# A change to a kernel

A Trainium2 kernel in raw Bass. Each change is traced through the code before it is run; then its result is given, and at the end why.

## The inputs

The reference program's inputs, by name, type and shape:

~~~text
L0_attn_x: float32 [2, 1024, 256]
L0_attn_W_in: float32 [1344, 256]
L0_attn_conv_w: float32 [768, 4]
L0_attn_dt_bias: float32 [64]
L0_attn_A_log: float32 [64]
L0_attn_D: float32 [64]
L0_attn_norm_w: float32 [512]
L0_attn_W_out: float32 [256, 512]
L0_ffn_w_gate: float32 [256, 8]
L0_ffn_w_gate_up: float32 [8, 256, 256]
L0_ffn_w_down: float32 [8, 128, 256]
L0_ffn_w_sh_gate_up: float32 [256, 1024]
L0_ffn_w_sh_down: float32 [512, 256]
L1_attn_w_qkv: float32 [768, 256]
L1_attn_b_qkv: float32 [768]
L1_attn_w_out: float32 [256, 256]
L1_attn_b_out: float32 [256]
L1_ffn_w1: float32 [1024, 256]
L1_ffn_b1: float32 [1024]
L1_ffn_w2: float32 [256, 1024]
L1_ffn_b2: float32 [256]
L2_attn_ln_scale: float32 [256]
L2_attn_ln_bias: float32 [256]
L2_attn_mix_k: float32 [256]
L2_attn_mix_v: float32 [256]
L2_attn_mix_r: float32 [256]
L2_attn_time_first: float32 [256]
L2_attn_time_decay: float32 [256]
L2_attn_Wk: float32 [256, 256]
L2_attn_Wv: float32 [256, 256]
L2_attn_Wr: float32 [256, 256]
L2_attn_Wo: float32 [256, 256]
L2_ffn_wq_gate: int32 [704, 256]
L2_ffn_s_gate: float32 [704]
L2_ffn_wq_up: int32 [704, 256]
L2_ffn_s_up: float32 [704]
L2_ffn_wq_down: int32 [256, 704]
L2_ffn_s_down: float32 [256]
L3_attn_ln1_g: float32 [256]
L3_attn_ln1_b: float32 [256]
L3_attn_ln2_g: float32 [256]
L3_attn_ln2_b: float32 [256]
L3_attn_tm_g: float32 [256]
L3_attn_tm_b: float32 [256]
L3_attn_time_decay: float32 [256]
L3_attn_time_first: float32 [256]
L3_attn_Wk: float32 [256, 256]
L3_attn_Wv: float32 [256, 256]
L3_attn_Wr: float32 [256, 256]
L3_attn_Wo: float32 [256, 256]
L3_attn_bo: float32 [256]
L3_attn_cm_g: float32 [256]
L3_attn_cm_b: float32 [256]
L3_attn_Wck: float32 [256, 1024]
L3_attn_Wcv: float32 [1024, 256]
L3_attn_Wcr: float32 [256, 256]
L3_ffn_router_weight: float32 [8, 256]
L3_ffn_router_bias: float32 [8]
L3_ffn_gate_up_proj: float32 [8, 256, 512]
L3_ffn_gate_up_proj_bias: float32 [8, 512]
L3_ffn_down_proj: float32 [8, 256, 256]
L3_ffn_down_proj_bias: float32 [8, 256]
~~~

## The kernel

This version passes the check below. Parts that the changes do not touch are left out, as marked.

~~~python
from contextlib import ExitStack
import concourse.bass as bass
from concourse import mybir
from concourse.alu_op_type import AluOpType as ALU
F32 = mybir.dt.float32
BF16 = mybir.dt.bfloat16
I32 = mybir.dt.int32
U32 = mybir.dt.uint32
ACT = mybir.ActivationFunctionType
AX = mybir.AxisListType
P = 128
BATCH, SEQ, DIM = 2, 1024, 256
TOKENS = BATCH * SEQ
TILES = TOKENS // P
GROUP = 512
GT = GROUP // P
HALVES = SEQ // GROUP
DK = DIM // P
HID, HEADS, HEAD_P, STATE, CONV_K = 512, 64, 8, 128, 4
# ... lines 20 to 43 left out
Q_BLK = -(-QH // P)
ZERO_POINT = 128.0
# ... lines 46 to 51 stand in the diff
class Event:
    def __init__(self, sem, per, credit=0, base=0):
        self.sem, self.per, self.credit, self.base = sem, per, credit, base
    def grant(self, eng):
        eng.sem_inc(self.sem, self.credit)
    def done(self, trip, n=None):
        n = self.per - 1 if n is None else n
        return self.base + self.credit + trip * self.per + n + 1
    def room(self, trip, n=0):
        return self.base + trip * self.per + n + 1
# ... lines 62 to 65 left out
    def wait_room(self, pe, trip, n):
        pe.wait_ge(self.freed.sem, self.freed.room(trip, n))
    def wait_filled(self, eng, trip, n):
        eng.wait_ge(self.filled.sem, self.filled.done(trip, n))
def spread(ap, axis, n):
    wide = ap.unsqueeze(axis)
    shape = list(wide.shape)
    shape[axis] = n
    return wide.broadcast_to(shape)
def layer0(nc, mem, ctx, io):
    sb, ps, sem = mem.scoped(ctx, "l0")
    BLK = 32
    NB = P // BLK
    PIECES, PH = 4, HEADS // 4
# ... lines 80 to 83 left out
    col, row = mem.col, mem.l0_row
    w, l1, moe = mem.l0, mem.l1, mem.moe
    before = sb("before", [P, 1, P])
    after = sb("after", [P, P])
# ... lines 88 to 93 left out
    xnT = sb("xnT", [P, DK, GROUP])
# ... lines 95 to 118 left out
    turn = sb("turn", [P, NB, BLK])
# ... lines 120 to 129 left out
    slot_f = sb("slot_f", [P, TOP_K, TILES])
    slot_u, share = mem.slot_u, mem.share
# ... lines 132 to 135 left out
    fill = flat[:, 0:P].rearrange("p (e t) -> p e t", e=N_EXP)
# ... lines 137 to 142 left out
    lg, rank, chosen, first = [t.rearrange("p (t e) -> p t e", e=N_EXP) for t in tables[0:4]]
    prior = tables[4]
    count, upto, restart = [t.rearrange("p (e t) -> p e t", e=N_EXP) for t in tables[5:8]]
    xn = xa[:, 0:GT, :]
    got = [xa[:, i, :] for i in range(TOP_K * GT)]
    xg = [xa[:, 8 + i, :] for i in range(3)]
# ... lines 149 to 154 left out
    STEPS = MOE_TILES + 3
    FIRST, LAST = (0, 3), (GROUPS - 1, 1)
    places = [(g, c, k) for g in range(GROUPS) for c in range(NCH) for k in range(PIECES)
              if FIRST <= (g, c) < LAST]
    places = sorted(places + [places[3 * i + 2] for i in range(STEPS - len(places))])
    assert len(places) == STEPS
    steps_at = {}
    for f, place in enumerate(places):
# ... lines 163 to 205 left out
    jobs = Jobs(mem, banks, 1, order)
# ... lines 207 to 249 left out
    ranked = Event(sem("l0_ranked"), 1)
# ... lines 251 to 257 left out
    slots_in, slots_out = mem.slots_in, mem.slots_out
# ... lines 259 to 345 left out
        def mm(out, lhsT, rhs, start=True, stop=True, **kw):
            return nc.tensor.matmul(out, lhsT, rhs, start=start, stop=stop, **kw)
# ... lines 348 to 426 left out
                    last = nc.tensor.transpose(jobs.bank(("tx", f))[:, k * P:(k + 1) * P],
                                               xg[f % 3][:, k * P:(k + 1) * P], ident[:, :])
# ... lines 429 to 678 left out
                nc.scalar.activation(oe[i % 2], jobs.bank(("dn", i))[:, 0:DIM], ACT.Copy).then_inc(oe_ready.sem, 1)
# ... lines 680 to 842 left out
        def scatter(t):
            if t == 0:
                pool.wait_ge(moe.slots_ready, 1)
                pool.wait_ge(cleared, 16 * CLEARS)
            for i in range(TOP_K):
                nc.gpsimd.indirect_dma_start(slots_in, bass.IndirectOffsetOnAxis(slot_u[:, i, t:t + 1], 0),
                                             xa[:, t, :], None).then_inc(moe.scattered, 16)
# ... lines 850 to 1262 left out
        self.banks, self.place = banks, {}
# ... lines 1264 to 1276 left out
    def bank(self, job):
        return self.banks[:, self.place[job][0], :]
    def wait_room(self, pe, trip, job):
        b, n = self.place[job]
        pe.wait_ge(self.freed[b].sem, self.freed[b].room(trip, n))
    def fill(self, last, job):
        last.then_inc(self.filled[self.place[job][0]].sem, 1)
    def wait_filled(self, eng, trip, job):
        b, n = self.place[job]
        eng.wait_ge(self.filled[b].sem, self.filled[b].done(trip, n))
    def free(self, last, job):
        last.then_inc(self.freed[self.place[job][0]].sem, 1)
# ... lines 1289 to 1306 left out
    sb, ps, sem = mem.scoped(ctx, "l1")
    x, ident, ones, col, row, w = mem.x, mem.ident, mem.ones, mem.col, mem.row, mem.l1
# ... lines 1309 to 1311 left out
    xn = mem.xa[:, 0:GT, :]
    xnT = sb("xnT", [P, DK, SEQ])
# ... lines 1314 to 1347 left out
    jobs = Jobs(mem, banks, BATCH, order)
# ... lines 1349 to 1370 left out
        def mm(out, lhsT, rhs, start=True, stop=True):
            return nc.tensor.matmul(out, lhsT, rhs, start=start, stop=stop)
# ... lines 1373 to 1379 left out
                        last = nc.tensor.transpose(jobs.bank(("xnT", hf, k))[:, t * P:(t + 1) * P],
                                                   xn[:, t, k * P:(k + 1) * P], ident[:, :])
# ... lines 1382 to 1453 left out
                nc.scalar.activation(xnT[:, 1, half], jobs.bank(("xnT", hf, 1)), ACT.Copy).then_inc(xnT_act.sem, 1)
# ... lines 1455 to 1495 left out
        def power(n):
            pool.wait_ge(moments_ready.sem, moments_ready.done(0, n))
            tiles = slice(n * GT, (n + 1) * GT)
            nc.gpsimd.tensor_tensor(rstd[:, tiles], moments[:, tiles, 1], mem.neg_half[:, tiles], ALU.pow).then_inc(
                rstd_ready.sem, 1)
# ... lines 1501 to 1584 left out
                nc.vector.tensor_copy(xnT[:, 0, hf * GROUP:(hf + 1) * GROUP], jobs.bank(("xnT", hf, 0))).then_inc(xnT_dve.sem, 1)
# ... lines 1586 to 1661 left out
def layer2(nc, mem, ctx, io):
    sb, ps, sem = mem.scoped(ctx, "l2")
    x, ident, ones, col, row, w = mem.x, mem.ident, mem.ones, mem.col, mem.row, mem.l2
    groups = BATCH * HALVES
    stats = sb("stats", [P, TILES, 6])
    xn, moments, above, rstd, rstd2 = [mem.third.xn, mem.third.moments, mem.third.above, mem.third.rstd, mem.third.rstd2]
    xnT = sb("xnT", [P, DK, GROUP])
# ... lines 1669 to 1699 left out
    jobs = Jobs(mem, banks, 1, [(n, i % 8) for i, n in enumerate(names)])
# ... lines 1701 to 1728 left out
        def mm(out, lhsT, rhs, start=True, stop=True):
            return nc.tensor.matmul(out, lhsT, rhs, start=start, stop=stop)
# ... lines 1731 to 1825 left out
            nc.scalar.activation(xnT[:, 1, :], jobs.bank(("xnT", g, 1)), ACT.Copy).then_inc(xT_act.sem, 1)
# ... lines 1827 to 1892 left out
    def _(dve):
# ... lines 1894 to 1924 left out
            nc.vector.tensor_copy(xnT[:, 0, :], jobs.bank(("xnT", g, 0))).then_inc(xT_dve.sem, 1)
# ... lines 1926 to 2016 left out
        def gated(g):
# ... lines 2018 to 2064 left out
        last = groups - 1
# ... lines 2066 to 2075 left out
            jobs.free(nc.vector.tensor_tensor(xt, xt, jobs.bank(("last", t))[:, 0:DIM], ALU.add), ("last", t))
# ... lines 2077 to 2081 left out
CM_BLK = 8
GROUPS = TOKENS // GROUP
TOP_K = 2
MOE_TILES = (TOP_K * TOKENS - N_EXP) // P + N_EXP
def moe_slot(i):
    steps = []
    if i < MOE_TILES:
# ... lines 2089 to 2094 stand in the diff
        steps.append(("dn", i - 2))
    if i < MOE_TILES:
        steps.append(("act", i))
    return steps
def layer3(nc, mem, ctx, io, out):
    sb, ps, sem = mem.scoped(ctx, "l3")
    x, ident, ones, col, row, w = mem.x, mem.ident, mem.ones, mem.col, mem.row, mem.l3
# ... lines 2102 to 2104 left out
    xn = mem.xa
    tmp = mem.third.xn
    xnT = sb("xnT", [P, DK, GROUP])
    xlT = sb("xlT", [P, DK, 1 + GROUP])
    mixT = sb("mixT", [P, DK, GROUP])
# ... lines 2110 to 2113 left out
    xcT = sb("xcT", [P, DK, 1 + GROUP])
    rc = sb("rc", [P, GT, DIM])
    lmax = sb("lmax", [P, TILES])
    moments_x, above, rstd_x, rstd_l = mem.next.moments, mem.next.above, mem.next.rstd, mem.next.rstd_l
    pairs = TILES * N_EXP * N_EXP
# ... lines 2119 to 2124 stand in the diff
    keep = sb("keep", [P, DK])
    kcT = mem.region_c[:, 0:CM_BLK * GROUP].rearrange("p (a n) -> p a n", a=CM_BLK)
    rT = mem.region_c[:, CM_BLK * GROUP:CM_BLK * GROUP + DK * SEQ].rearrange("p (a n) -> p a n", a=DK)
    lg = sb("lg", [P, TILES, N_EXP])
    rank = sb("rank", [P, TILES, N_EXP])
# ... lines 2130 to 2132 left out
    prior = early[:, 0:P]
# ... lines 2134 to 2138 left out
    slot_f = sb("slot_f", [P, TOP_K, TILES])
    slot_u = sb("slot_u", [P, TOP_K, TILES], U32)
# ... lines 2141 to 2143 left out
    xg = [dead[:, 0, :], dead[:, 1, :], dead[:, 2, :]]
    xgT = [dead[:, 3, :].rearrange("p (k t) -> p k t", k=DK), w.spare[:, 0, :].rearrange("p (k t) -> p k t", k=DK)]
    oe = [w.spare[:, 1, :], w.spare[:, 2, :]]
    hT = [mem.region_c[:, CM_BLK * GROUP + DK * SEQ:CM_BLK * GROUP + DK * SEQ + DIM].rearrange("p (k t) -> p k t", k=DK),
# ... lines 2148 to 2151 left out
    bias_f = sb("bias_f", [P, 48])
# ... lines 2153 to 2160 stand in the diff
    flat = xnT[:, :, :].rearrange("p a n -> p (a n)").rearrange("p (a d) -> p a d", d=DIM)
    got = [flat[:, i, :] for i in range(4)] + [dead[:, i, :] for i in range(4)]
    PAIRS = len(got) // TOP_K
    bias_d = nc.dram_tensor("l3_bias_rows", (3, N_EXP * DIM), BF16).ap()
# ... lines 2165 to 2186 stand in the diff
            names += [("xnT", n, k) for k in range(DK)]
        elif step == "route":
# ... lines 2189 to 2194 stand in the diff
            names += [("v", n, k) for k in range(DK)] + [("r", n, k) for k in range(DK)]
        elif step in ("tx", "gu", "dn"):
            names += [(step, n)]
        elif step == "time_row":
            names += [("time_row", n)]
        elif step == "turn":
            names += [("to", n, t) for t in range(GT // 2)]
# ... lines 2202 to 2208 stand in the diff
    measured = {"mx": "nx", "mm": "nm", "turn": "turn", "nc": "nc"}
    norm_steps = [(measured[step], n) for step, n in PLAN if step in measured]
    norm_at = {step: i for i, step in enumerate(norm_steps)}
    moments_ready = Event(mem.moments_ready, len(norm_steps), base=3 * (TILES // GT))
    rstd_ready = Event(mem.rstd_ready, len(norm_steps), base=3 * (TILES // GT))
    normed = [(step, n) for step, n in PLAN if step in ("nx", "nm", "nc")]
    normed_at = {step: i for i, step in enumerate(normed)}
    normed_ready = Event(sem("l3_normed_ready"), len(normed))
# ... lines 2217 to 2221 left out
    ranked = Event(sem("l3_ranked"), GROUPS)
# ... lines 2223 to 2225 left out
    owner_ready = sem("l3_owner_ready")
# ... lines 2227 to 2234 stand in the diff
    hT_ready = Event(moe.hT_ready, MOE_TILES, base=MOE_TILES)
    oe_ready = Event(moe.oe_ready, MOE_TILES, base=MOE_TILES)
    added = Event(moe.added, TILES, base=TILES)
    out_written = sem("out_written")
    vmix_ready = Event(sem("l3_vmix_ready"), BATCH)
# ... lines 2240 to 2258 stand in the diff
            for i in range(GU_AHEAD * n, min(GU_AHEAD * (n + 1), MOE_TILES)):
                e = sp.value_load(owner[0:1, i:i + 1], min_val=0, max_val=N_EXP - 1)
                sp.dma_start(w.gate_up[:, i % (2 * GU_AHEAD), :], io["l3_gate_up"][bass.ds(e * P, P), :]).then_inc(
                    moe.gu_landed[n % 2], 16)
# ... lines 2263 to 2277 stand in the diff
                sp.dma_start(mem.slots_out[n * P:(n + 1) * P, :], oe[n % 2]).then_inc(moe.oe_out[n % 2], 16)
# ... lines 2279 to 2284 left out
    def _(pe):
        def mm(out, lhsT, rhs, start=True, stop=True):
            return nc.tensor.matmul(out, lhsT, rhs, start=start, stop=stop)
# ... lines 2288 to 2294 left out
        def turn_x(g):
            if g == GROUPS - 1:
                pe.wait_ge(normed_ready.sem, normed_ready.done(0, normed_at["nx", g]))
            turn_all("xnT", g, xn, g * GT)
        def route(g):
            pe.wait_ge(turned_0.sem, turned_0.done(0, turned_at["turn_x", g]))
            pe.wait_ge(turned_1.sem, turned_1.done(0, turned_at["turn_x", g]))
            jobs.wait_room(pe, 0, ("route", g))
# ... lines 2303 to 2306 left out
            jobs.fill(last, ("route", g))
        def dispatch(_):
            pe.wait_ge(consts_ready, 1)
            pe.wait_ge(ranked.sem, 1)
            jobs.wait_room(pe, 0, "counts")
# ... lines 2312 to 2319 stand in the diff
                                           ident[:, :])
            jobs.fill(last, ("tx", i))
        expert = {}
        def gu(i):
# ... lines 2324 to 2326 left out
            jobs.wait_room(pe, 0, ("gu", i))
# ... lines 2328 to 2335 left out
        def dn(i):
# ... lines 2337 to 2339 left out
            jobs.wait_room(pe, 0, ("dn", i))
# ... lines 2341 to 2347 left out
        def turn_l(g):
            pe.wait_ge(normed_ready.sem, normed_ready.done(0, normed_at["nm", g]))
            turn_all("xl", g, tmp, 0)
        def mix(g):
            pe.wait_ge(turned_0.sem, turned_0.done(0, turned_at["turn_l", g]))
            pe.wait_ge(turned_1.sem, turned_1.done(0, turned_at["turn_l", g]))
# ... lines 2354 to 2362 left out
        def time_row(b):
            pe.wait_ge(vmix_ready.sem, vmix_ready.done(0, b))
            jobs.wait_room(pe, 0, ("time_row", b))
# ... lines 2366 to 2370 left out
        def turn(g):
# ... lines 2372 to 2381 left out
        def turn_c(g):
            pe.wait_ge(normed_ready.sem, normed_ready.done(0, normed_at["nc", g]))
            turn_all("xc", g, tmp, 0)
# ... lines 2385 to 2390 stand in the diff
                    at = 1 + (2 * t + i) * P
                    for k in range(DK):
# ... lines 2393 to 2404 stand in the diff
                jobs.wait_room(pe, 0, ("vc", g, t))
                for i in range(2):
                    at = (2 * t + i) * P
                    for f in range(CM_BLK):
# ... lines 2409 to 2415 stand in the diff
        for step, n in PLAN:
            if step in parts:
                parts[step](n)
    @block.scalar
    def _(act):
        def turn_x(g):
            if g > 1:
                jobs.wait_filled(act, 0, ("route", g - 2))
            for k, turned in enumerate((turned_0, turned_1)):
                jobs.wait_filled(act, 0, ("xnT", g, k))
                nc.scalar.activation(rows_T[g % 2][:, k, :], jobs.bank(("xnT", g, k)), ACT.Copy).then_inc(turned.sem, 1)
                jobs.free(act.drain(), ("xnT", g, k))
        def decays(_):
            act.wait_ge(consts_ready, 1)
            steps = toT[:, :, :].rearrange("p a n -> p (a n)")
# ... lines 2431 to 2433 left out
        def weights(_):
            act.wait_ge(ranked.sem, 1)
            nc.scalar.activation(lg[:, :, :], lg[:, :, :], ACT.Exp).then_inc(dec_then_exp, 1)
        def turn_l(g):
            jobs.wait_filled(act, 0, ("xl", g, 1))
            act.wait_ge(mix_ready.sem, mix_ready.room(0, g))
            nc.scalar.activation(xlT[:, 1, 1:], jobs.bank(("xl", g, 1)), ACT.Identity, bias=col("tm_b", 1),
                                 scale=col("tm_g", 1)).then_inc(turned_1.sem, 1)
            jobs.free(act.drain(), ("xl", g, 1))
        def mix(g):
            hf = g % HALVES
            half = slice(hf * GROUP, (hf + 1) * GROUP)
# ... lines 2446 to 2449 left out
        def tx(i):
            jobs.wait_filled(act, 0, ("tx", i))
            if i >= 2:
                jobs.wait_filled(act, 0, ("gu", i - 2))
            nc.scalar.activation(xgT[i % 2].rearrange("p k t -> p (k t)"), jobs.bank(("tx", i))[:, 0:DIM],
                                 ACT.Copy).then_inc(xgT_ready.sem, 1)
            jobs.free(act.drain(), ("tx", i))
        def sigmoid(i):
            act.wait_ge(g_ready.sem, g_ready.done(0, i))
            nc.scalar.activation(s_[:, :], g_[:, i % 2, :], ACT.Sigmoid, scale=ALPHA).then_inc(s_ready.sem, 1)
        def dn(i):
            jobs.wait_filled(act, 0, ("dn", i))
            if i >= 2:
                act.wait_ge(moe.oe_out[i % 2], oe_base[i % 2] + 16 * (i // 2))
            nc.scalar.activation(oe[i % 2], jobs.bank(("dn", i))[:, 0:DIM], ACT.Copy).then_inc(oe_ready.sem, 1)
            jobs.free(act.drain(), ("dn", i))
        def scale(g):
            hf = g % HALVES
            act.wait_ge(u_row_ready.sem, u_row_ready.done(0, g // HALVES))
            if g > 0:
                jobs.wait_filled(act, 0, ("to", g - 1, GT // 2 - 1))
            for k in range(DK):
                last = nc.scalar.activation(toT[:, k, :], rT[:, k, hf * GROUP:(hf + 1) * GROUP], ACT.Copy,
                                            scale=ucol[:, k:k + 1])
            last.then_inc(to_ready.sem, 1)
            act.drain()
# ... lines 2476 to 2497 stand in the diff
            if step in parts:
                parts[step](n)
    @block.gpsimd
    def _(pool):
        def consts(_):
            nc.gpsimd.iota(toT[:, :, :].rearrange("p a n -> p (a n)"), pattern=[[-1, SEQ]], base=SEQ - 1,
                           channel_multiplier=0, allow_small_or_imprecise_dtypes=True)
            nc.gpsimd.memset(prior[:, :], 1.0)
            nc.gpsimd.memset(restart[:, :, :], 1.0)
            nc.gpsimd.memset(ones_b[:, :], 1.0)
# ... lines 2508 to 2513 stand in the diff
            pool.drain()
            nc.gpsimd.affine_select(out=prior[:, :], in_=prior[:, :], compare_op=ALU.is_gt, fill=0.0,
                                    base=0, pattern=[[1, P]], channel_multiplier=-1)
            nc.gpsimd.affine_select(out=restart[:, :, :], in_=restart[:, :, :], compare_op=ALU.is_gt, fill=0.0,
                                    base=0, pattern=[[0, N_EXP], [1, TILES]], channel_multiplier=0)
            pool.drain().then_inc(consts_ready, 1)
        def power(step):
            def one(g):
                n = norm_at[step, g]
                pool.wait_ge(moments_ready.sem, moments_ready.done(0, n))
                nc.gpsimd.tensor_tensor(rstd[:, :], moments[:, :, 1], mem.neg_half[:, 0:GT], ALU.pow).then_inc(
                    rstd_ready.sem, 1)
            return one
        def power_x(g):
            tiles = slice(g * GT, (g + 1) * GT)
            pool.wait_ge(moments_ready.sem, moments_ready.done(0, norm_at["nx", g]))
            nc.gpsimd.tensor_tensor(rstd_x[:, tiles], above[:, tiles], mem.neg_half[:, 0:GT], ALU.pow).then_inc(
                rstd_ready.sem, 1)
        def power_l(_):
# ... lines 2533 to 2538 left out
            nc.gpsimd.tensor_scalar(rstd_l[:, tiles], rstd_l[:, tiles], L3_EPS, None, ALU.add)
# ... lines 2540 to 2552 stand in the diff
                    pool.wait_ge(moe.oe_out[i], oe_base[i] + 16 * ((MOE_TILES - i + 1) // 2))
# ... lines 2554 to 2556 left out
            for i in range(TOP_K):
                nc.gpsimd.indirect_dma_start(got[TOP_K * (t % PAIRS) + i], None, mem.slots_out,
# ... lines 2559 to 2565 stand in the diff
    @block.vector
    def _(dve):
# ... lines 2568 to 2591 left out
        def measure_x(g):
# ... lines 2593 to 2601 left out
        def norm_x(g):
            dve.wait_ge(rstd_ready.sem, rstd_ready.done(0, norm_at["nx", g]))
# ... lines 2604 to 2606 left out
            last.then_inc(normed_ready.sem, 1)
        def route(g):
            jobs.wait_filled(dve, 0, ("route", g))
            last = nc.vector.tensor_tensor(lg[:, g * GT:(g + 1) * GT, :], jobs.bank(("route", g))[
                :, 0:GT * N_EXP].rearrange("p (t e) -> p t e", e=N_EXP), spread(row("router_bias"), 1, GT), ALU.add)
            jobs.free(last, ("route", g))
        def rank_all(_):
# ... lines 2614 to 2628 left out
            dve.drain().then_inc(ranked.sem, 1)
        def dispatch(_):
# ... lines 2631 to 2661 left out
            place = total[:, :, :].rearrange("p e t -> p (e t)").rearrange("p (t e) -> p t e", e=N_EXP)
# ... lines 2663 to 2668 left out
            nc.vector.tensor_tensor(both[0], place, first[:, :, :], ALU.mult)
            dve.drain()
            nc.vector.tensor_tensor(both[1], place, chosen[:, :, :], ALU.mult)
            nc.vector.tensor_reduce(slot_f[:, 0, :], both[0], AX.X, ALU.add)
            dve.drain()
            nc.vector.tensor_reduce(slot_f[:, 1, :], both[1], AX.X, ALU.add)
# ... lines 2675 to 2680 stand in the diff
            nc.vector.tensor_tensor(second, lg[:, :, :], chosen[:, :, :], ALU.mult)
# ... lines 2682 to 2690 left out
        def bias(_):
# ... lines 2692 to 2699 left out
            dve.nop().then_inc(bias_split, 1)
            nc.vector.tensor_scalar(gu_bias[:, :, I_BLK:], gu_bias[:, :, I_BLK:], 1.0, None, ALU.add)
        def tile_biases(_):
# ... lines 2703 to 2710 left out
        def gu(i):
            jobs.wait_filled(dve, 0, ("gu", i))
# ... lines 2713 to 2715 left out
                last = nc.vector.tensor_scalar(dst[:, i % 2, at:at + P], jobs.bank(("gu", i))[:, b * P:(b + 1) * P],
                                               tile_bias[:, i, b:b + 1], limit, ALU.add, ALU.min)
                if b == I_BLK - 1:
                    last.then_inc(g_ready.sem, 1)
            jobs.free(dve.drain(), ("gu", i))
        def activate(i):
# ... lines 2722 to 2724 left out
            if i >= 2:
                jobs.wait_filled(dve, 0, ("dn", i - 2))
# ... lines 2727 to 2729 left out
        def norm_l(g):
# ... lines 2731 to 2739 left out
        def measure_m(g):
            measure(lambda t: tmp[:, t, :], L3_EPS)
        def norm_m(g):
            normalise(norm_at["nm", g], lambda t: tmp[:, t, :], lambda t: tmp[:, t, :]).then_inc(normed_ready.sem, 1)
        def turn_l(g):
# ... lines 2745 to 2750 left out
            dve.wait_ge(turned_1.sem, turned_1.done(0, turned_at["turn_l", g]))
# ... lines 2752 to 2759 left out
        def mix(g):
            hf = g % HALVES
            half = slice(hf * GROUP, (hf + 1) * GROUP)
# ... lines 2763 to 2771 left out
        def time_row(b):
            nc.vector.tensor_tensor(vmix[:, :], vm[:, 0, :], vm[:, 1, :], ALU.add).then_inc(vmix_ready.sem, 1)
            if b > 0:
                dve.wait_ge(to_ready.sem, to_ready.done(0, b * HALVES - 1))
            jobs.wait_filled(dve, 0, ("time_row", b))
            bo = COL_AT["bo"]
            nc.vector.tensor_tensor(ucol[:, :], jobs.bank(("time_row", b))[:, 0:DK], mem.cols[:, bo:bo + DK],
                                    ALU.add).then_inc(u_row_ready.sem, 1)
            jobs.free(dve.drain(), ("time_row", b))
        def turn(g):
# ... lines 2782 to 2789 left out
        def norm_o(g):
            normalise(norm_at["turn", g], lambda t: x2[:, t, :], lambda t: tmp[:, t, :], "ln2_g", "ln2_b")
            xg4 = x[:, g * GT:(g + 1) * GT, :]
            nc.vector.tensor_tensor(xg4, xg4, x2[:, :, :], ALU.add)
            dve.drain()
        def norm_c(g):
            measure(lambda t: tmp[:, t, :], L3_EPS)
# ... lines 2797 to 2818 stand in the diff
                jobs.wait_filled(dve, 0, ("vc", g, t))
                dve.wait_ge(rc_ready.sem, rc_ready.done(0, g * GT // 2 + t))
                rt = rc[:, 2 * t:2 * t + 2, :]
                last = nc.vector.tensor_tensor(rt, rt, jobs.bank(("vc", g, t)).rearrange("p (t d) -> p t d", t=2),
# ... lines 2823 to 2829 stand in the diff
            for i in range(TOP_K):
                last = nc.vector.scalar_tensor_tensor(out=x[:, t, :], in0=got[TOP_K * (t % PAIRS) + i],
                                                      scalar=share[:, i, t:t + 1], in1=x[:, t, :],
                                                      op0=ALU.mult, op1=ALU.add)
# ... lines 2834 to 2842 stand in the diff
        nc.vector.tensor_scalar(keep[:, :], mem.cols[:, tf:tf + DK], -1.0, 1.0, ALU.mult, ALU.add)
        dve.wait_ge(mem.row_ready, 16)
        for step, n in PLAN:
            if step in parts:
                parts[step](n)
# ... lines 2848 to 2856 left out
class Memory(Named):
    def __init__(self, nc, ctx):
        self.nc, self.ctx = nc, ctx
    def scoped(self, ctx, prefix):
        nc = self.nc
        def sb(name, shape, dt=F32):
            return ctx.enter_context(nc.sbuf_tensor(f"{prefix}_{name}", shape, dt))
        def ps(name, shape, dt=F32):
            return ctx.enter_context(nc.psum_tensor(name, shape, dt))
        def sem(name):
            return self.ctx.enter_context(nc.semaphore(name))
        return sb, ps, sem
    def after_l0(self):
        sb, _, sem = self.scoped(self.ctx, "mid")
# ... lines 2871 to 2873 left out
        n.xn, n.moments = sb("third_xn", [P, GT, DIM]), sb("third_moments", [P, TILES, 2])
# ... lines 2875 to 2884 left out
        w.sem = sem("w_l2")
        w = self.l3 = Named()
        w.sem, w.loads = sem("w_l3"), 8
# ... lines 2888 to 2894 left out
        w.ck = take(DK, CM_BLK * P)
# ... lines 2896 to 2923 left out
    def row(self, name):
        at = ROW_AT[name]
        return self.rows[:, at:at + dict(ROWS)[name]]
def start_up(mem):
    sb, _, sem = mem.scoped(mem.ctx, "all")
    mem.x = sb("x", [P, TILES, DIM])
    mem.ident = sb("ident", [P, P])
    mem.ones = sb("ones", [P, P])
    mem.neg_half = sb("neg_half", [P, TILES])
    mem.lower = sb("lower", [P, N_EXP, N_EXP])
    mem.cols = sb("cols", [P, N_COLS])
    mem.l0_rows = sb("l0_rows", [P, N_L0_ROWS])
    mem.x_ready, mem.col_ready = sem("x_ready"), sem("col_ready")
    mem.l0_row_ready, mem.row_ready = sem("l0_row_ready"), sem("row_ready")
    mem.moments_ready, mem.rstd_ready = sem("moments_ready"), sem("rstd_ready")
    mem.const_ready, mem.n_const = sem("const_ready"), 1
    mem.psum_filled = [sem(f"psum_filled{b}") for b in range(8)]
    mem.psum_freed = [sem(f"psum_freed{b}") for b in range(8)]
    mem.filled_base, mem.freed_base = [0] * 8, [0] * 8
    moe = mem.moe = Named()
    moe.slots_ready, moe.scattered = sem("moe_slots_ready"), sem("moe_scattered")
    moe.xg_landed = [sem(f"moe_xg_landed{i}") for i in range(3)]
    moe.xgT_ready, moe.s_ready = sem("moe_xgT_ready"), sem("moe_s_ready")
    moe.hT_ready = sem("moe_hT_ready")
    moe.gu_landed = [sem(f"moe_gu_landed{i}") for i in range(2)]
    moe.oe_ready, moe.oe_out = sem("moe_oe_ready"), [sem(f"moe_oe_out{i}") for i in range(2)]
    moe.fetched, moe.added = [sem(f"moe_fetched{t}") for t in range(TILES)], sem("moe_added")
    mem.slots_in = mem.nc.dram_tensor("slots_in", (MOE_TILES * P, DIM), F32).ap()
    mem.slots_out = mem.nc.dram_tensor("slots_out", (MOE_TILES * P, DIM), F32).ap()
    mem.xa = sb("xa", [P, TILES, DIM])
    mem.slot_u = sb("slot_u", [P, TOP_K, TILES], U32)
    mem.share = sb("share", [P, TOP_K, TILES])
    mem.region_a = sb("region_a", [P, 13088])
    mem.region_b = sb("region_b", [P, 6144])
# ... lines 2958 to 2964 left out
    mem.v_bias, mem.q_bias = w.out[:, 0, :], take(1, DK)[:, 0, :]
# ... lines 2966 to 3058 left out
~~~

## The check

Each version is built for the chip and then run in the instruction-level simulator with its race detector on. The run must end, and the outputs must be finite and agree with the reference within bounds. A version can fail by a data race, a semaphore race, a deadlock, NaN or inf, wrong values, a read of memory that it has not written, or a refusal by the build. The simulator fills memory that was never written with NaN and refuses most reads of bytes that still belong to an earlier tile. The race detector takes semaphore waits and drains, with what follows from them, as order. Queue order serves between TensorE's matmuls and transposes, except in the row-tile case below; on another engine it does not order a compute instruction's write after an earlier compute instruction's read, whatever the distance. It also counts as data races, when nothing orders them, two engines on one PSUM bank and 32-partition quadrant, reads included; two matmuls from different row tiles of one tiling mode into one bank and quadrant; and two Pool instructions in which different Q7 cores both read or both write the same 16 partitions, the cores being counted from each operand's start partition. A wait on an engine's compute instruction covers its earlier compute instructions. Most reads of SBUF or PSUM bytes last written under another tensor's name are refused, padding included.

## Change 1, to the kernel above

~~~diff
--- before.py
+++ after.py
@@ -46,6 +46,7 @@
 def q_rows(u):
     return min(P, QH - u * P)
 GU_AHEAD = 4
+WHOLE = 1.5 * 2.0 ** 23
 def gu_landed(i):
     n = i // GU_AHEAD
     return 16 * sum(min(GU_AHEAD, MOE_TILES - GU_AHEAD * m) for m in range(n % 2, n + 1, 2))
@@ -2089,6 +2090,8 @@
         steps.append(("gu", i))
     if i + 1 < MOE_TILES:
         steps.append(("tx", i + 1))
+    if i + 4 < MOE_TILES:
+        steps.append(("row", i + 4))
     if i < MOE_TILES:
         steps.append(("sig", i))
     if 0 <= i - 2 < MOE_TILES:
@@ -2119,6 +2122,9 @@
     gt, eq = [b[:, 0:pairs].rearrange("p (t e f) -> p t e f", e=N_EXP, f=N_EXP)
               for b in (rc[:, :, :].rearrange("p t d -> p (t d)"), xcT[:, :, :].rearrange("p k n -> p (k n)"))]
     rows_T = [xnT, mixT]
+    is_place = [b.rearrange("p (n q) -> p n q", q=P) for b in (
+        rc[:, :, :].rearrange("p t d -> p (t d)"), xcT[:, :, :].rearrange("p k n -> p (k n)")[:, 0:8 * P],
+        xnT[:, :, :].rearrange("p k n -> p (k n)"), tmp[:, :, :].rearrange("p t d -> p (t d)"))]
     vm = sb("vm", [P, HALVES, DK])
     vmix = sb("vmix", [P, DK])
     ucol = sb("ucol", [P, DK])
@@ -2153,8 +2159,15 @@
     bias_p = sb("bias_p", [P, 3, 16], BF16)
     gu_bias = bias_f[:, 0:32].rearrange("p (e b) -> p e b", e=N_EXP)
     expert_no = sb("expert_no", [P, N_EXP])
+    place_no = sb("place_no", [P, P])
+    tile_at = sb("tile_at", [P, MOE_TILES])
+    token_no = sb("token_no", [P, TILES])
+    place = sb("place", [P, TOP_K, TILES])
+    tile_of = sb("tile_of", [P, TOP_K, TILES])
+    token_u = sb("token_u", [P, MOE_TILES], U32)
     hit = sb("hit", [P, MOE_TILES, N_EXP])
     picked = sb("picked", [P, MOE_TILES, 2 * I_BLK, N_EXP])
+    is_tile = picked[:, :, :, :].rearrange("p i b e -> p (i b e)").rearrange("p (n i) -> p n i", i=MOE_TILES)
     tile_bias = sb("tile_bias", [P, MOE_TILES, 2 * I_BLK])
     dn_bias = sb("dn_bias", [3, N_EXP, DIM], BF16)
     ones_b = sb("ones_b", [3, P], BF16)
@@ -2165,22 +2178,21 @@
     banks = ps("l3_banks", [P, 8, GROUP])
     PLAN = [("mx", 3), ("turn_x", 0), ("nx", 3), ("turn_x", 1), ("route", 0), ("nl", 0), ("turn_x", 2), ("route", 1),
             ("mm", 0), ("turn_x", 3), ("consts", 0), ("pl", 0), ("route", 2), ("route", 3), ("rank", 0), ("nm", 0),
-            ("dispatch", 0), ("scatter", 0), ("turn_l", 0), ("bias", 0), ("nl", 1), ("scatter", 1), ("mm", 1), ("mix", 0),
-            ("nm", 1), ("scatter", 2), ("turn_l", 1), ("weights", 0), ("scatter", 3), ("mix", 1),
-            ("scatter", 4), ("nl", 2), ("mm", 2), ("time_row", 0), ("scale", 0), ("nm", 2), ("turn_l", 2),
-            ("scatter", 5), ("scatter", 6), ("turn", 0), ("scatter", 7), ("no", 0), ("mix", 2), ("nc", 0),
-            ("tile_bias", 0), ("tx", 0)]
-    beside = {0: [("turn_c", 0)], 1: [("kc", 0), ("scale", 1)], 3: [("turn", 1)], 4: [("vc", 0), ("no", 1)],
-              5: [("nc", 1)], 6: [("turn_c", 1)], 7: [("kc", 1)],
-              10: [("vc", 1)], 13: [("nl", 3)], 14: [("mm", 3), ("nm", 3)],
-              15: [("turn_l", 3)], 16: [("mix", 3)], 17: [("time_row", 1), ("scale", 2)], 18: [("turn", 2)],
-              19: [("no", 2)], 21: [("nc", 2)], 23: [("turn_c", 2), ("scale", 3)], 25: [("turn", 3)],
-              26: [("no", 3)], 28: [("nc", 3)]}
+            ("dispatch", 0), ("turn_l", 0), ("mix", 0), ("places", 0), ("bias", 0), ("tokens", 0), ("row", 0), ("row", 1),
+            ("row", 2), ("mix_v", 0), ("nl", 1), ("mm", 1), ("tile_bias", 0), ("tx", 0), ("row", 3), ("nm", 1)]
+    beside = {0: [("turn_l", 1)], 1: [("mix", 1), ("nl", 2)], 2: [("mix_v", 1), ("time_row", 0), ("scale", 0)],
+              3: [("mm", 2), ("weights", 0)], 4: [("nm", 2), ("turn_l", 2)], 5: [("turn", 0)], 6: [("mix", 2), ("no", 0)],
+              7: [("mix_v", 2), ("nc", 0)], 9: [("turn_c", 0), ("scale", 1)],
+              10: [("turn", 1), ("kc", 0), ("no", 1), ("nc", 1)],
+              13: [("turn_c", 1), ("vc", 0), ("nl", 3), ("mm", 3), ("nm", 3)], 14: [("vc_x", 0)], 15: [("turn_l", 3)],
+              17: [("mix", 3)], 18: [("mix_v", 3), ("time_row", 1), ("scale", 2)],
+              20: [("turn", 2), ("kc", 1), ("no", 2), ("nc", 2)],
+              24: [("turn_c", 2), ("scale", 3), ("turn", 3), ("vc", 1), ("no", 3), ("nc", 3)], 25: [("vc_x", 1)]}
     for i in range(MOE_TILES + 2):
         PLAN += moe_slot(i) + beside.get(i, [])
-    PLAN += [("fetch", t) for t in range(TILES)] + [("kc", 2)] + [("add", t) for t in range(2)]
-    PLAN += [("vc", 2), ("turn_c", 3)] + [("add", t) for t in range(2, 6)] + [("kc", 3)]
-    PLAN += [("add", t) for t in range(6, 12)] + [("vc", 3)] + [("add", t) for t in range(12, TILES)]
+    PLAN += [("fetch", t) for t in range(TILES)] + [("kc", 2)] + [("add", t) for t in range(6)]
+    PLAN += [("turn_c", 3), ("vc", 2)] + [("add", t) for t in range(6, 10)] + [("kc", 3), ("vc_x", 2)]
+    PLAN += [("add", t) for t in range(10, 15)] + [("vc", 3), ("vc_x", 3), ("add", 15)]
     names = []
     for step, n in PLAN:
         if step == "turn_x":
@@ -2189,6 +2201,8 @@
             names += [("route", n)]
         elif step == "dispatch":
             names += ["counts"]
+        elif step == "places":
+            names += ["tokens"]
         elif step == "turn_l":
             names += [("xl", n, k) for k in range(DK)]
         elif step == "mix":
@@ -2202,7 +2216,7 @@
         elif step == "turn_c":
             names += [("xc", n, k) for k in range(DK)]
         elif step == "kc":
-            names += [("rc", n, t) for t in range(GT // 2)] + [("kc", n, f) for f in range(CM_BLK)]
+            names += [("kc", n, f) for f in range(CM_BLK)] + [("rc", n, t) for t in range(GT // 2)]
         elif step == "vc":
             names += [("vc", n, t) for t in range(GT // 2)]
     jobs = Jobs(mem, banks, 1, [(n, i % 8) for i, n in enumerate(names)])
@@ -2227,8 +2241,9 @@
     bias_moved, bias_split = sem("l3_bias_moved"), sem("l3_bias_split")
     moe = mem.moe
     gu_base = [gu_landed(max(i for i in range(MOE_TILES) if i // GU_AHEAD % 2 == n)) for n in range(2)]
-    xg_base, oe_base = 16 * (MOE_TILES // 3), [16 * ((MOE_TILES - i + 1) // 2) for i in range(2)]
-    scattered_base, fetched_base = 16 * TOP_K * TILES, 16 * TOP_K
+    rows_landed = moe.fetched[TILES - 3:]
+    stored_base, rows_base, oe_base = 16 * (MOE_TILES // 3), 16 * TOP_K, [16 * ((MOE_TILES - i + 1) // 2) for i in range(2)]
+    fetched_base = 16 * TOP_K
     xgT_ready = Event(moe.xgT_ready, MOE_TILES, base=MOE_TILES)
     g_ready = Event(sem("l3_g_ready"), MOE_TILES)
     s_ready = Event(moe.s_ready, MOE_TILES, base=MOE_TILES)
@@ -2240,19 +2255,22 @@
     u_row_ready = Event(sem("l3_u_row_ready"), BATCH)
     to_ready = Event(sem("l3_to_ready"), GROUPS)
     rc_ready = Event(sem("l3_rc_ready"), GROUPS * GT // 2)
-    relu_ready = Event(sem("l3_relu_ready"), GROUPS * CM_BLK)
+    gated = Event(sem("l3_gated"), GROUPS)
     kc_ready = Event(sem("l3_kc_ready"), GROUPS * CM_BLK)
     block = ctx.enter_context(nc.Block())
     @block.sync
     def _(sp):
         sp.dma_start(bias_f[:, :], io["l3_bias"]).then_inc(bias_moved, 16)
+        rows_d = mem.slots_in[0:TOKENS, :].rearrange("(g t p) d -> g p t d", p=P, t=GT)
+        for g in range(GROUPS):
+            if g == GROUPS - 1:
+                sp.wait_ge(normed_ready.sem, normed_ready.done(0, normed_at["nx", g]))
+            sp.dma_start(rows_d[g], xn[:, g * GT:(g + 1) * GT, :]).then_inc(moe.xg_landed[0], 16)
         sp.wait_ge(bias_split, 1)
         for i in range(3):
             sp.dma_start(bias_d[i, :].rearrange("(p c) -> p c", p=P), bias_p[:, i, :]).then_inc(bias_moved, 16)
         sp.wait_ge(bias_moved, 16 * 4)
         sp.dma_start(dn_bias[:, :, :].rearrange("a e n -> a (e n)"), bias_d).then_inc(bias_moved, 16)
-        def load(i):
-            sp.dma_start(xg[i % 3], mem.slots_in[i * P:(i + 1) * P, :]).then_inc(moe.xg_landed[i % 3], 16)
         def tile_weights(n):
             if n > 1:
                 jobs.wait_filled(sp, 0, ("gu", GU_AHEAD * (n - 1) - 1))
@@ -2263,15 +2281,9 @@
         sp.wait_ge(owner_ready, 1)
         tile_weights(0)
         tile_weights(1)
-        sp.wait_ge(moe.scattered, scattered_base + 16 * TOP_K * TILES)
-        for i in range(3):
-            load(i)
         for i in range(MOE_TILES + 2):
             if i % GU_AHEAD == 0 and 0 < i < MOE_TILES - GU_AHEAD:
                 tile_weights(i // GU_AHEAD + 1)
-            if i + 3 < MOE_TILES:
-                jobs.wait_filled(sp, 0, ("tx", i))
-                load(i + 3)
             if i >= 2:
                 n = i - 2
                 sp.wait_ge(oe_ready.sem, oe_ready.done(0, n))
@@ -2312,8 +2324,17 @@
             every = chosen[:, :, :].rearrange("p t e -> p (t e)")
             mm(jobs.bank("counts")[:, 0:P], prior[:, :], every)
             jobs.fill(mm(jobs.bank("counts")[:, P:2 * P], ones[:, 0:P], every), "counts")
+        def tokens(_):
+            jobs.wait_room(pe, 0, "tokens")
+            for j in range(4):
+                pe.wait_ge(ranked.sem, 2 + j)
+                for n in range(8):
+                    pair = 8 * j + n
+                    last = mm(jobs.bank("tokens")[:, 0:MOE_TILES], is_place[j][:, n, :], is_tile[:, pair, :],
+                              pair == 0, pair == TOP_K * TILES - 1)
+            jobs.fill(last, "tokens")
         def tx(i):
-            pe.wait_ge(moe.xg_landed[i % 3], xg_base + 16 * (i // 3 + 1))
+            pe.wait_ge(rows_landed[i % 3], rows_base + 16 * (i // 3 + 1))
             jobs.wait_room(pe, 0, ("tx", i))
             for k in range(DK):
                 last = nc.tensor.transpose(jobs.bank(("tx", i))[:, k * P:(k + 1) * P], xg[i % 3][:, k * P:(k + 1) * P],
@@ -2385,6 +2406,12 @@
         def channel_in(g):
             pe.wait_ge(turned_0.sem, turned_0.done(0, turned_at["turn_c", g]))
             pe.wait_ge(turned_1.sem, turned_1.done(0, turned_at["turn_c", g]))
+            for f in range(CM_BLK):
+                jobs.wait_room(pe, 0, ("kc", g, f))
+                for k in range(DK):
+                    last = mm(jobs.bank(("kc", g, f)), w.ck[:, k, f * P:(f + 1) * P], xcT[:, k, 0:GROUP],
+                              k == 0, k == DK - 1)
+                jobs.fill(last, ("kc", g, f))
             for t in range(GT // 2):
                 jobs.wait_room(pe, 0, ("rc", g, t))
                 for i in range(2):
@@ -2393,12 +2420,6 @@
                         last = mm(jobs.bank(("rc", g, t))[:, i * DIM:(i + 1) * DIM], xcT[:, k, at:at + P],
                                   w.cr[:, k, :], k == 0, k == DK - 1)
                 jobs.fill(last, ("rc", g, t))
-            for f in range(CM_BLK):
-                jobs.wait_room(pe, 0, ("kc", g, f))
-                for k in range(DK):
-                    last = mm(jobs.bank(("kc", g, f)), w.ck[:, k, f * P:(f + 1) * P], xcT[:, k, 0:GROUP],
-                              k == 0, k == DK - 1)
-                jobs.fill(last, ("kc", g, f))
         def channel_out(g):
             pe.wait_ge(kc_ready.sem, kc_ready.done(0, (g + 1) * CM_BLK - 1))
             for t in range(GT // 2):
@@ -2409,7 +2430,7 @@
                         last = mm(jobs.bank(("vc", g, t))[:, i * DIM:(i + 1) * DIM], kcT[:, f, at:at + P],
                                   w.cv[:, f, :], f == 0, f == CM_BLK - 1)
                 jobs.fill(last, ("vc", g, t))
-        parts = {"turn_x": turn_x, "route": route, "dispatch": dispatch, "tx": tx, "gu": gu, "dn": dn,
+        parts = {"turn_x": turn_x, "route": route, "dispatch": dispatch, "places": tokens, "tx": tx, "gu": gu, "dn": dn,
                  "turn_l": turn_l, "mix": mix, "time_row": time_row, "turn": turn, "turn_c": turn_c,
                  "kc": channel_in, "vc": channel_out}
         pe.wait_ge(w.sem, 16 * w.loads)
@@ -2476,22 +2497,28 @@
         def turn_c(g):
             jobs.wait_filled(act, 0, ("xc", g, 1))
             if g > 0:
-                act.wait_ge(kc_ready.sem, kc_ready.done(0, g * CM_BLK - 1))
+                jobs.wait_filled(act, 0, ("kc", g - 1, CM_BLK - 1))
+            if g % HALVES:
+                nc.scalar.activation(xcT[:, 1, 0:1], xcT[:, 1, GROUP:], ACT.Copy)
+                act.drain()
             nc.scalar.activation(xcT[:, 1, 1:], jobs.bank(("xc", g, 1)), ACT.Identity, bias=col("cm_b", 1),
                                  scale=col("cm_g", 1)).then_inc(turned_1.sem, 1)
             jobs.free(act.drain(), ("xc", g, 1))
         def channel_in(g):
+            if g > 0:
+                jobs.wait_filled(act, 0, ("vc", g - 1, GT // 2 - 1))
+            for f in range(CM_BLK):
+                jobs.wait_filled(act, 0, ("kc", g, f))
+                nc.scalar.activation(kcT[:, f, :], jobs.bank(("kc", g, f)), ACT.Relu)
+                jobs.free(act.drain(), ("kc", g, f))
+                nc.scalar.activation(kcT[:, f, :], kcT[:, f, :], ACT.Square).then_inc(kc_ready.sem, 1)
+            if g > 0:
+                act.wait_ge(gated.sem, gated.done(0, g - 1))
             for t in range(GT // 2):
                 jobs.wait_filled(act, 0, ("rc", g, t))
                 nc.scalar.activation(rc[:, 2 * t:2 * t + 2, :].rearrange("p t d -> p (t d)"),
                                      jobs.bank(("rc", g, t)), ACT.Sigmoid).then_inc(rc_ready.sem, 1)
                 jobs.free(act.drain(), ("rc", g, t))
-            if g > 0:
-                jobs.wait_filled(act, 0, ("vc", g - 1, GT // 2 - 1))
-            for f in range(CM_BLK):
-                jobs.wait_filled(act, 0, ("kc", g, f))
-                nc.scalar.activation(kcT[:, f, :], jobs.bank(("kc", g, f)), ACT.Relu).then_inc(relu_ready.sem, 1)
-                jobs.free(act.drain(), ("kc", g, f))
         parts = {"turn_x": turn_x, "dispatch": decays, "weights": weights, "turn_l": turn_l, "mix": mix,
                  "tx": tx, "sig": sigmoid, "dn": dn, "scale": scale, "turn_c": turn_c, "kc": channel_in}
         for step, n in PLAN:
@@ -2508,6 +2535,12 @@
             nc.gpsimd.iota(steps128[:, :], pattern=[[P, TILES]], base=0, channel_multiplier=0,
                            allow_small_or_imprecise_dtypes=True)
             nc.gpsimd.iota(tile_no[:, :], pattern=[[1, MOE_TILES]], base=0, channel_multiplier=0,
+                           allow_small_or_imprecise_dtypes=True)
+            nc.gpsimd.iota(place_no[:, :], pattern=[[1, P]], base=0, channel_multiplier=0,
+                           allow_small_or_imprecise_dtypes=True)
+            nc.gpsimd.iota(tile_at[:, :], pattern=[[P, MOE_TILES]], base=0, channel_multiplier=0,
+                           allow_small_or_imprecise_dtypes=True)
+            nc.gpsimd.iota(token_no[:, :], pattern=[[P, TILES]], base=0, channel_multiplier=1,
                            allow_small_or_imprecise_dtypes=True)
             nc.gpsimd.iota(expert_no[:, :], pattern=[[1, N_EXP]], base=0, channel_multiplier=0,
                            allow_small_or_imprecise_dtypes=True)
@@ -2540,13 +2573,15 @@
             pool.drain()
             nc.gpsimd.tensor_tensor(rstd_l[:, tiles], rstd_l[:, tiles], mem.neg_half[:, 0:GT], ALU.pow).then_inc(
                 rstd_l_ready, 1)
-        def scatter(g):
-            if g == 0:
-                pool.wait_ge(moe.slots_ready, 2)
-            for t in range(2 * g, 2 * g + 2):
-                for i in range(TOP_K):
-                    nc.gpsimd.indirect_dma_start(mem.slots_in, bass.IndirectOffsetOnAxis(slot_u[:, i, t:t + 1], 0),
-                                                 xn[:, t, :], None).then_inc(moe.scattered, 16)
+        def row(i):
+            if i == 0:
+                pool.wait_ge(moe.slots_ready, 3)
+                pool.wait_ge(moe.xg_landed[0], stored_base + 16 * GROUPS)
+            if i >= 3:
+                jobs.wait_filled(pool, 0, ("tx", i - 3))
+            nc.gpsimd.indirect_dma_start(xg[i % 3], None, mem.slots_in,
+                                         bass.IndirectOffsetOnAxis(token_u[:, i:i + 1], 0)).then_inc(
+                rows_landed[i % 3], 16)
         def fetch(t):
             if t == 0:
                 for i in range(2):
@@ -2559,7 +2594,7 @@
                                              bass.IndirectOffsetOnAxis(slot_u[:, i, t:t + 1], 0)).then_inc(
                     moe.fetched[t % PAIRS], 16)
         parts = {"consts": consts, "mx": power_x, "pl": power_l, "mm": power("nm"),
-                 "turn": power("turn"), "nc": power("nc"), "scatter": scatter, "fetch": fetch}
+                 "turn": power("turn"), "nc": power("nc"), "row": row, "fetch": fetch}
         for step, n in PLAN:
             if step in parts:
                 parts[step](n)
@@ -2675,6 +2710,32 @@
             dve.drain()
             nc.vector.tensor_copy(slot_u[:, :, :], slot_f[:, :, :])
             dve.drain().then_inc(moe.slots_ready, 1)
+        def places(_):
+            pairs = TOP_K * TILES
+            nc.vector.tensor_scalar(tile_of[:, :, :], slot_f[:, :, :], 1.0 / P, -(P - 1.0) / (2 * P), ALU.mult, ALU.add)
+            dve.drain()
+            nc.vector.tensor_scalar(tile_of[:, :, :], tile_of[:, :, :], WHOLE, None, ALU.add)
+            dve.drain()
+            nc.vector.tensor_scalar(tile_of[:, :, :], tile_of[:, :, :], WHOLE, float(P), ALU.subtract, ALU.mult)
+            dve.drain()
+            nc.vector.tensor_tensor(place[:, :, :], slot_f[:, :, :], tile_of[:, :, :], ALU.subtract)
+            dve.drain()
+            nc.vector.tensor_tensor(is_tile[:, :, :], spread(tile_of[:, :, :].rearrange("p c t -> p (c t)"), 2, MOE_TILES),
+                                    spread(tile_at[:, :], 1, pairs), ALU.is_equal)
+            dve.drain()
+            for c in range(TOP_K):
+                half = is_tile[:, c * TILES:(c + 1) * TILES, :]
+                nc.vector.tensor_tensor(half, half, spread(token_no[:, :], 2, MOE_TILES), ALU.mult)
+            for j in range(4):
+                own = place[:, :, :].rearrange("p c t -> p (c t)")[:, 8 * j:8 * j + 8]
+                nc.vector.tensor_tensor(is_place[j], spread(own, 2, P), spread(place_no[:, :], 1, 8), ALU.is_equal)
+                dve.drain().then_inc(ranked.sem, 1)
+        def tokens(_):
+            jobs.wait_filled(dve, 0, "tokens")
+            nc.vector.tensor_copy(token_u[:, :], jobs.bank("tokens")[:, 0:MOE_TILES])
+            last = dve.drain()
+            jobs.free(last, "tokens")
+            dve.nop().then_inc(moe.slots_ready, 1)
         def weights(_):
             dve.wait_ge(dec_then_exp, 2)
             second = junk[:, 0:P].rearrange("p (t e) -> p t e", e=N_EXP)
@@ -2797,22 +2858,17 @@
             normalise(norm_at["nc", g], lambda t: tmp[:, t, :], lambda t: tmp[:, t, :]).then_inc(normed_ready.sem, 1)
         def turn_c(g):
             jobs.wait_filled(dve, 0, ("xc", g, 0))
-            if g == 0:
+            if g > 0:
+                jobs.wait_filled(dve, 0, ("kc", g - 1, CM_BLK - 1))
+            if g % HALVES:
+                nc.vector.tensor_copy(xcT[:, 0, 0:1], xcT[:, 0, GROUP:])
+                dve.drain()
+            else:
                 nc.vector.memset(xcT[:, :, 0:1], 0.0)
             nc.vector.tensor_scalar(xcT[:, 0, 1:], jobs.bank(("xc", g, 0)), col("cm_g", 0), col("cm_b", 0),
                                     ALU.mult, ALU.add).then_inc(turned_0.sem, 1)
             jobs.free(dve.drain(), ("xc", g, 0))
             jobs.wait_filled(dve, 0, ("xc", g, 1))
-        def channel_in(g):
-            for f in range(CM_BLK):
-                dve.wait_ge(relu_ready.sem, relu_ready.done(0, g * CM_BLK + f))
-                if f == CM_BLK - 1:
-                    if g % HALVES == 0:
-                        nc.vector.tensor_copy(xcT[:, :, 0:1], xcT[:, :, GROUP:])
-                    else:
-                        nc.vector.memset(xcT[:, :, 0:1], 0.0)
-                    dve.drain()
-                nc.vector.tensor_tensor(kcT[:, f, :], kcT[:, f, :], kcT[:, f, :], ALU.mult).then_inc(kc_ready.sem, 1)
         def channel_out(g):
             xg4 = x[:, g * GT:(g + 1) * GT, :]
             for t in range(GT // 2):
@@ -2823,7 +2879,8 @@
                                                ALU.mult)
                 jobs.free(last, ("vc", g, t))
             dve.drain()
-            nc.vector.tensor_tensor(xg4, xg4, rc[:, :, :], ALU.add)
+            last = nc.vector.tensor_tensor(xg4, xg4, rc[:, :, :], ALU.add)
+            last.then_inc(gated.sem, 1)
             dve.drain()
         def add(t):
             dve.wait_ge(moe.fetched[t % PAIRS], fetched_base + 16 * TOP_K * (t // PAIRS + 1))
@@ -2834,9 +2891,10 @@
                 if i + 1 < TOP_K:
                     dve.drain()
             last.then_inc(added.sem, 1)
-        parts = {"mx": measure_x, "nx": norm_x, "route": route, "rank": rank_all, "dispatch": dispatch, "weights": weights,
-                 "bias": bias, "tile_bias": tile_biases, "gu": gu, "act": activate, "nl": norm_l, "mm": measure_m, "nm": norm_m, "no": norm_o, "turn_l": turn_l, "mix": mix,
-                 "time_row": time_row, "turn": turn, "nc": norm_c, "turn_c": turn_c, "kc": channel_in, "vc": channel_out, "add": add}
+        parts = {"mx": measure_x, "nx": norm_x, "route": route, "rank": rank_all, "dispatch": dispatch, "places": places, "tokens": tokens, "weights": weights,
+                 "bias": bias, "tile_bias": tile_biases, "gu": gu, "act": activate, "nl": norm_l, "mm": measure_m, "nm": norm_m, "no": norm_o, "turn_l": turn_l,
+                 "mix_v": mix, "time_row": time_row, "turn": turn, "nc": norm_c, "turn_c": turn_c, "vc_x": channel_out,
+                 "add": add}
         jobs.grant(dve)
         mix_ready.grant(dve)
         tf = COL_AT["l3_time_first"]
~~~

### Trace

1. The diff, hunk by hunk.
 - `WHOLE` is a rounding constant; `moe_slot` gains `("row", i + 4)`.
 - `is_place` overlays rc, xcT, xnT and tmp; `is_tile` overlays picked.
 - New SBUF tensors: place_no, tile_at, token_no, place, tile_of, token_u.
 - PLAN is reordered: mix splits into mix/mix_v, vc into vc/vc_x, and the kc jobs precede the rc jobs.
 - SP stores xn into `slots_in` on `xg_landed[0]`. Its loads become Pool gathers on `moe.fetched[13..15]`.
 - PE gains `tokens`. In channel_in, ACT takes over the square and DVE loses its part. turn_c carries column 0; `gated` orders rc.
 - Pool gains three iotas and `row`; DVE gains `places` and `tokens`.

2. Shapes. N_EXP is 8 (P = TILES * N_EXP), and MOE_TILES = 4088 // 128 + 8 = 39. The 32 columns of `gu_bias` over 8 experts give 2*I_BLK = 4. Picked holds 39*4*8 = 1248 floats and is_tile needs 32*39 = 1248. rc, xnT and tmp hold 1024 each; xcT holds 1026 and is cut to 8*P = 1024. All views fit. New space is about 1.1 KiB, and the total is not printed.

3. Arithmetic in `places`. Does rounding give slot // 128? slot/128 - 127/256 has offsets within ±0.496 of the tile number, so adding and subtracting 1.5*2^23 rounds to it. Slot 0 gives 0; slot 127 gives 0.496, hence 0; slot 128 gives 0.504, hence 1. Times 128 it equals `tile_at` = 128i. Token number is t*128+p, and `rows_d` with "(g t p)" stores that same row. The matmuls sum pairs 0..31, start at pair 0 and stop at 31. An unused slot gets token 0, a valid row. The indexing agrees.

4. Overlay hazards before the writes. xnT was read by PE in route 0 and 2; DVE's `route` waited for those fills. tmp was read by turn_l(0); DVE waits `turned_1`, and ACT's increment follows `wait_filled(act, 0, ("xl", g, 1))`. gt and eq were DVE's own, drained before `ranked`. After the writes, each `dve.drain().then_inc(ranked.sem, 1)` gives 2..5, and PE waits `2 + j`. The drain at j = 0 also covers the products in is_tile.

5. Overlay hazards afterwards. DVE's `tokens` waits the PE fill before ("nl", 1) overwrites tmp and tile_bias overwrites picked. ACT's later writes to rc and xcT wait for PE jobs issued after the token matmuls, and a wait covers earlier instructions. The iota tensors are behind consts_ready: PE waits it before counts, while DVE's own dispatch lines are not printed.

6. Semaphore counts. slots_ready reaches 3 with tokens' `dve.nop()` after a drain. xg_landed[0] stands at 16*13 after layer 0 and gains 64; Pool waits for the total, so no partial sum of the four stores matters. fetched[13..15] start at 32. row 0 gives 48, and row 3 waits ("tx", 0), which waited 48, so one gather per semaphore is in flight. The last, row 38, goes to index 2 and target 32 + 16*13. Fetch uses only fetched[0..3] since PAIRS is 4. Counts agree.

7. Do xg overwrites race? row i waits `("tx", i - 3)`, the last reader. The definition of `dead` is left out; rows 0..2 start only after the stores land and the token matmuls end.

8. Banks. tokens is job 19, bank 3, after route 3. mix 0 holds jobs 15..18. The next job on bank 7 is ("xl", 1, 0), job 23, issued in beside[0], after DVE's mix_v 0. mix 1 holds 27..30; three jobs of slot 2 separate it from mix_v 1, fewer than eight. Middle: vc 0 in beside[13] is followed by gu 14, tx 15 and dn 12 before vc_x 0. Tail: ("kc", 3, 6) needs the bank of ("vc", 2, 0), freed by vc_x 2, where DVE waits only for vc 2 and the rc of group 2. No cycle there.

9. Engine-order cycles. Pool's row 3 waits tx 0, earlier in PLAN; row i+4 waits tx i+1 of the same slot, issued first by PE. Power for nm 1 precedes row 3 on Pool. SP's stores wait nx 3, before bias needs SP. No loop of waits appears.

10. turn_c. It waits only `("kc", g - 1, CM_BLK - 1)`, while the rc matmuls now come later and read xcT. Is xcT overwritten under them? Both engines also wait for ("xc", g, k), transposes PE issues after channel_in(g-1): kc 0 at 10 before turn_c 1 at 13, kc 1 at 20 before turn_c 2 at 24, kc 2 before turn_c 3. The fill covers the rc reads.

11. Carry column. At g = 1 each engine copies column 512 to 0, drains, then overwrites 1:. At g = 2 DVE memsets both halves of column 0, including the one ACT copied at g = 1. PE waited turned_1 before kc 1, and DVE waits that kc fill. At g = 3 ACT's copy follows kc 2, behind turned_0. Ordered throughout.

12. channel_in on ACT. Relu, drain, then an in-place Square that increments kc_ready; PE waits the last of the group. The next Relu waits ("vc", g-1, 1). rc is rewritten after `gated.done(0, g - 1)`, and vc_x 0, 1, 2 precede what depends on kc 1, 2, 3. scale ends in a drain, so ACT's mix 2 write of rT is ordered after scale 0's read; mix 3 follows scale 1.

13. Tail of x. Now add 8 and 9 precede vc_x 2, and add 12..14 precede vc_x 3. Sums commute, and channel_out drains before and after its update of x, so DVE is ordered with itself. Does SP send a tile out before its channel part arrives? `added` previously implied vc_x for the tile. The store lines, 2279 to 2284, are left out. If stores go by group, add 11 and add 15 still follow vc_x 2 and vc_x 3; if by tile, tiles 8, 9 and 12..14 leave early and race with the `xg4` write. The plan places exactly add 10, 11 and add 15 after the updates, which fits group stores, but no printed line settles it.

14. ("weights", 0) moves to beside[3]. It reads chosen and lg, whose storage lines are partly left out; nothing printed overwrites them earlier.

15. Weighing. Every printed hazard closes. The riskiest new access is turn_c overwriting xcT behind the moved rc matmuls, closed by `jobs.wait_filled(act, 0, ("xc", g, 1))` and its DVE twin. The main doubt is the unprinted output store against the late vc_x; a fault there would show as a data race. The forecast is a pass, held with moderate confidence.

Verdict before the run: it passes the check (chance of passing: 64 in 100).

### Result

The version passed the check. It also gave the right result on a Trainium2 chip.

## Why change 1 passed

A near version failed with a data race:

~~~text
RaceCondition: Single-core race (core 0)
WRITE(l3_mixT) without proper synchronization with prior op READ(l3_mixT) which is PE instruction #3541, but this WRITE is only synchronized with PE instructions through #3534.
Prior Instruction I-12045 :  PE Matmult wait:S[psum_freed2]>=71 out=[dt.float32@l3_banks_set+1024:[[4096, 128], [1, 512]]] in=[dt.float32@l3_mixT_set:[[1024, 128], [1, 512]], dt.float32@all_region_b_set+640:[[6144, 128], [1, 128]]] start_tensor_calc=True stop_tensor_calc=False tile_size=(128, 128) tile_position=(0, 0) 
[cut]
~~~

From that version to this one:

~~~diff
--- before.py
+++ after.py
@@ -47,5 +47,5 @@
     return min(P, QH - u * P)
 GU_AHEAD = 4
-WHOLE = 2.0 ** 23
+WHOLE = 1.5 * 2.0 ** 23
 def gu_landed(i):
     n = i // GU_AHEAD
@@ -2125,5 +2125,5 @@
     is_place = [b.rearrange("p (n q) -> p n q", q=P) for b in (
         rc[:, :, :].rearrange("p t d -> p (t d)"), xcT[:, :, :].rearrange("p k n -> p (k n)")[:, 0:8 * P],
-        xnT[:, :, :].rearrange("p k n -> p (k n)"), mixT[:, :, :].rearrange("p k n -> p (k n)"))]
+        xnT[:, :, :].rearrange("p k n -> p (k n)"), tmp[:, :, :].rearrange("p t d -> p (t d)"))]
     vm = sb("vm", [P, HALVES, DK])
     vmix = sb("vmix", [P, DK])
~~~

The easiest break is `is_place`, which borrows four live buffers as DVE scratch. `places` writes them right after PE has been given `("mix", 0)`, and DVE waits for mix 0's results only at `("mix_v", 0)`, later in PLAN.

The passing version puts the fourth table in `tmp`. PE's last read of `tmp` there is the `turn_l(0)` transposes, and DVE has passed `dve.wait_ge(turned_1.sem, turned_1.done(0, turned_at["turn_l", g]))`; ACT raises that only after `jobs.wait_filled(act, 0, ("xl", g, 1))`.

The near version put it in `mixT`. Its message names a 512-column PE read of `mixT` into bank 2, #3541, with the write ordered only through #3534. Counting jobs, mix 0 holds 15 to 18, and 18 falls on bank 2: `("r", 0, 1)`. Eight mix matmuls numbered 3535 to 3542 would make #3541 the first of that job and #3534 the last instruction before mix; the loop is left out, so this is likely. The cut message omits the writer, likely the `is_equal` at `j == 3`.

The deciding rule, from the check and the message: a DVE write needs a wait covering PE's last read.

`WHOLE` differs too. With `2.0 ** 23`, slots 0 to 31 would round to -0.5, since fp32 spacing below 2^23 is 0.5. That fault was not run to a result.

The trace in hindsight. The forecast was right. Step 4 decided it: it named PE's readers of `tmp` and closed them with `turned_1`, the protection the near version lacked with `mixT`. Step 3's rounding at slots 0, 127 and 128 also recounts correctly for `1.5 * 2.0 ** 23`.



Step 13 rested on left-out store lines and a guess that stores go by group; the pass shows that the early adds do no harm in the simulator, and the chip run gave the right result, but the grouping itself stays unseen. Steps 7 and 14 leaned on left-out definitions. Step 15 ranked another access as riskiest than the scratch overlay that the near version broke.

To carry over. When a change borrows a live buffer as scratch, list its last readers on other engines at that point of the plan and find the wait that covers each; a matmul already issued but awaited only later still owns its operand.
